# A change to a kernel

A Trainium2 kernel in raw Bass. Each change is traced through the code before it is run; then its result is given, and at the end why.

## The inputs

From the reference program:

~~~python
kernel_name = 'mk_xattn_ffn_d4_seqx_r8_f9d2dc'
~~~

The reference program's inputs, by name, type and shape:

~~~text
x: float32 [16, 128, 256]
ctx_2048: float32 [16, 128, 256]
fside_S2_0: float32 [128]
mask_SxS2_bc0: bool [128, 128]
mask_BxS2_bk0: bool [16, 128]
L0_xattn_Wq: float32 [256, 256]
L0_xattn_bq: float32 [256]
L0_xattn_Wk: float32 [64, 256]
L0_xattn_bk: float32 [64]
L0_xattn_Wv: float32 [64, 256]
L0_xattn_bv: float32 [64]
L0_xattn_Wo: float32 [256, 256]
L0_xattn_bo: float32 [256]
L0_ffn_w_gate: float32 [1024, 256]
L0_ffn_w_up: float32 [1024, 256]
L0_ffn_w_down: float32 [256, 1024]
L1_xattn_k: float32 [16, 256]
L1_ffn_w_norm: float32 [256]
L1_ffn_w_router: float32 [256, 32]
L1_ffn_w_gate: float32 [32, 256, 176]
L1_ffn_w_up: float32 [32, 256, 176]
L1_ffn_w_down: float32 [32, 176, 256]
L1_ffn_sw_gate: float32 [256, 704]
L1_ffn_sw_up: float32 [256, 704]
L1_ffn_sw_down: float32 [704, 256]
L1_ffn_w_shared_gate: float32 [256, 1]
L2_xattn_Wq: float32 [256, 256]
L2_xattn_Wk: float32 [64, 256]
L2_xattn_Wv: float32 [64, 256]
L2_xattn_Wfc: float32 [256, 256]
L2_xattn_bfc: float32 [256]
L2_ffn_Wr: float32 [16, 256]
L2_ffn_bias: float32 [16]
L2_ffn_Wg: float32 [16, 256, 128]
L2_ffn_Wu: float32 [16, 256, 128]
L2_ffn_Wd: float32 [16, 128, 256]
L2_ffn_sWg: float32 [256, 128]
L2_ffn_sWu: float32 [256, 128]
L2_ffn_sWd: float32 [128, 256]
L3_ffn_gate_kernel: float32 [256, 8]
L3_ffn_wi_0: float32 [8, 256, 256]
L3_ffn_wi_1: float32 [8, 256, 256]
L3_ffn_wo: float32 [8, 256, 256]
~~~

## The kernel

This version passes the check below. Parts that the changes do not touch are left out, as marked.

~~~python
from contextlib import ExitStack, contextmanager
import numpy as np
import concourse.bass as bass
from concourse import mybir
P = 128
B = 16
T = B * P
D = 256
KC = D // P
H, HD = 32, 8
G = 8
R = H // G
# ... lines 13 to 53 left out
def after(t, n):
    return not isinstance(t, int) or t >= n
def ahead(t, n, total=B):
    return not isinstance(t, int) or t + n < total
# ... lines 58 to 64 left out
class Core:
# ... lines 66 to 95 left out
    def sb(self, name, shape, dt=F32, ctx=None):
        return (ctx or self.ctx).enter_context(self.nc.sbuf_tensor(name, shape, dt))
    def ps(self, name, shape, dt=F32, ctx=None):
        return (ctx or self.ctx).enter_context(self.nc.psum_tensor(name, shape, dt))
    def sem(self, name, ctx):
        s = ctx.enter_context(self.nc.semaphore(name))
        self.stage_sems.append(s.num)
        return s
# ... lines 104 to 118 left out
def finish_stats(dve, core):
# ... lines 120 to 123 left out
    dve.tensor_scalar(core.var_eps[:, :], core.stats[:, :, 1], LN_EPS, None, ALU.add)
def all_rstd(pool, core, done):
    pool.tensor_tensor(core.rstd[:, :], core.var_eps[:, :], core.minus_half[:, :], ALU.pow).then_inc(done, 1)
def normalise(dve, core, out, b):
    return dve.tensor_scalar(out, core.xt(b), core.stats[:, bass.ds(b, 1), 0], core.rstd[:, bass.ds(b, 1)],
                             ALU.subtract, ALU.mult)
def load_inputs(core):
    nc, dram = core.nc, core.dram
    with core.stage() as st:
        const = core.sem("load_const", st)
        x_in = [core.sem(f"x_in{n}", st) for n in range(B // X_PART)]
# ... lines 135 to 159 left out
        def _(dve):
            dve.wait_ge(const, 8)
            dve.tensor_reduce(core.head_of_row[:, :], band[:, :, :].rearrange("p g r -> p r g"), AX.X, ALU.add)
            dve.tensor_reduce(core.odd_head_of_row[:, :], band[:, :, :].rearrange("p g (odd two) -> p odd g two", two=2),
                              AX.XY, ALU.add)
# ... lines 165 to 183 left out
def hold_experts(core, name, ctx):
    E, FE = EXPERTS[name]
# ... lines 186 to 188 left out
def load_experts(core, sp, name):
    w_gu_all, w_d_all = core.experts[name]
    E = EXPERTS[name][0]
# ... lines 192 to 194 left out
def gqa_attention(core, name, w, masked):
    nc, dram = core.nc, core.dram
    with core.stage() as st:
        def sb(n, shape, dt=F32):
            return core.sb(f"{name}_{n}", shape, dt, st)
        def sem(n):
            return core.sem(f"{name}_{n}", st)
# ... lines 202 to 211 left out
        xn = sb("xn", [P, D])
# ... lines 213 to 228 left out
        (w_in, const_done, mask_done, xn_done, xnT_put, xnT_done, qk_put, qk_done,
         k_spread, v_put, v_done, s_put, max_done, exp_done, t_put, t_done, pv_put, o_done, r_put, attn_done,
         a_put, a_done, y_put, y_read) = (sem(n) for n in (
# ... lines 232 to 234 left out
        ctx_in = [sem(f"ctx_in{u}") for u in range(2)]
        n_loads = 10 if masked else 5
        rstd_done = sem("rstd_done")
# ... lines 238 to 263 left out
        def _(pool):
            all_rstd(pool, core, rstd_done)
# ... lines 266 to 275 left out
            def spread(b, u):
                if after(b, 2):
                    pool.wait_ge(s_put, b * G - G)
                if masked:
                    pool.tensor_tensor(mask[u][:, :], pair_neg[:, :], pad_neg[:, bass.ds(b * P, P)], ALU.add)\
# ... lines 281 to 289 left out
        def _(dve):
            def xn_of(b):
                if after(b, 1):
                    dve.wait_ge(xnT_put, b)
                normalise(dve, core, xn[:, :], b).then_inc(xn_done, 1)
            def values(b, u):
# ... lines 296 to 299 left out
                if masked:
                    dve.tensor_tensor(v_aug[u][:, :, 0:HD], psv, bias_v[:, :].rearrange("p (g d) -> p g d", g=G),
                                      ALU.add).then_inc(v_done, 1)
                else:
                    dve.tensor_copy(v_aug[u][:, :, 0:HD], psv).then_inc(v_done, 1)
            def find_max(b, c, j):
                n = b * G + 4 * c + j
                dve.wait_ge(s_put, n + 1)
                dve.tensor_reduce(neg_max[:, j, :], ps_s[j][:, :].rearrange("p (r k) -> p r k", r=R),
                                  AX.X, ALU.max, negate=True).then_inc(max_done, 1)
            def copy_probT(b, c, j):
                n = b * G + 4 * c + j
                dve.wait_ge(t_put, n + 1)
                if after(b, 1) and j == 0:
                    dve.wait_ge(pv_put, b * 2 + c - 1)
                dve.tensor_copy(probT[4 * c + j][:, :], ps_t[j % 2][:, :]).then_inc(t_done, 1)
            def weigh(b, u, c):
                dve.wait_ge(r_put, b * 2 + c + 1)
                o = ps_o[:, :].rearrange("p (r g e) -> p r g e", r=R, g=4)
                dve.reciprocal(recip[:, :, :], o[:, :, :, HD])
                dve.drain()
                if c == 0 and after(b, 2):
                    dve.wait_ge(a_put, b - 1)
                dve.tensor_tensor(attn[u][:, c * P:c * P + P].rearrange("p (g r d) -> p r g d", g=4, r=R),
                                  o[:, :, :, 0:HD], recip[:, :, :].unsqueeze(3).broadcast_to([P, R, 4, HD]),
                                  ALU.mult).then_inc(attn_done, 1)
            def add_to_x(b):
                dve.wait_ge(y_put, b + 1)
                dve.tensor_tensor(y_sb[:, :], ps_io[:, D:2 * D], bias_o[:, :], ALU.add).then_inc(y_read, 1)
                dve.drain()
                dve.tensor_tensor(core.xt(b), core.xt(b), y_sb[:, :], ALU.add)
                dve.drain()
                row_stats(dve, core, b)
            def batch(b, u):
                for c in range(2):
                    if c == 0 and ahead(b, 1):
                        xn_of(b + 1)
                    for j in range(4):
                        find_max(b, c, j)
                    before = (b, 0) if c else (b - 1, 1)
                    if c or after(b, 1):
                        copy_probT(*before, 0)
                        copy_probT(*before, 1)
                    if c == 0 and after(b, 2):
                        add_to_x(b - 2)
                    if c or after(b, 1):
                        copy_probT(*before, 2)
                        copy_probT(*before, 3)
                    if c == 1 and ahead(b, 1):
                        values(b + 1, 1 - u)
                    if after(b, 1):
                        weigh(b - 1, 1 - u, c)
            dve.wait_ge(rstd_done, 1)
            xn_of(0)
# ... lines 354 to 357 left out
            for j in range(4):
                copy_probT(B - 1, 1, j)
            weigh(B - 1, 1, 0)
            add_to_x(B - 2)
            weigh(B - 1, 1, 1)
            add_to_x(B - 1)
            finish_stats(dve, core)
        @block.scalar
        def _(act):
# ... lines 367 to 372 left out
            def copy_qk(b, u):
# ... lines 374 to 378 left out
                for n, (to, bias) in enumerate(((kT, "k"), (qT[u], "q"))):
                    for c in range(KC):
                        src = ps_io[:, (KC - KC * n + c) * P:(KC - KC * n + c + 1) * P]
                        if masked:
                            act.activation(to[:, c, :], src, ACT.Identity,
                                           bias=(bias_q if bias == "q" else bias_k)[:, c:c + 1]).then_inc(qk_done, 1)
                        else:
                            act.activation(to[:, c, :], src, ACT.Copy).then_inc(qk_done, 1)
            def exps(b, c, j):
                n = b * G + 4 * c + j
                act.wait_ge(max_done, n + 1)
                if after(b, 1):
                    act.wait_ge(t_put, n - 7)
                for r in range(R):
                    last = act.activation(prob[4 * c + j][:, r * P:r * P + P], ps_s[j][:, r * P:r * P + P], ACT.Exp,
                                          bias=neg_max[:, j, r:r + 1])
                last.then_inc(exp_done, 1)
# ... lines 396 to 406 left out
            def batch(b, u):
                for c in range(2):
                    exps(b, c, 0)
                    exps(b, c, 1)
                    if c == 1 and ahead(b, 1):
# ... lines 412 to 414 left out
                    exps(b, c, 2)
                    exps(b, c, 3)
                    if after(b, 1):
                        copy_o(b - 1, c)
                    if c == 0 and ahead(b, 1):
# ... lines 420 to 429 left out
        def _(pe):
            def turn_xn(b):
# ... lines 432 to 434 left out
                elif b:
                    pe.wait_ge(v_done, b)
                for c in range(KC):
                    last = pe.transpose(ps_io[:, c * P:c * P + P], xn[:, c * P:c * P + P], core.ident[:, :])
# ... lines 439 to 453 left out
            def scores(b, c, u):
                if masked:
                    if c == 0:
                        pe.wait_ge(mask_done, b + 1)
                    for j in range(4):
                        if c or after(b, 1):
                            pe.wait_ge(exp_done, b * G + 4 * c + j - 3)
                        pe.matmul(ps_s[j][:, :].rearrange("p (r k) -> p r k", r=R), core.identb[:, :],
                                  mask[u][:, :].unsqueeze(1).broadcast_to([P, R, P]), start=True, stop=False)
                pe.wait_ge(k_spread, b * 2 + c + 1)
                for j in range(4):
                    rows = slice(32 * j, 32 * j + 32)
                    if not masked and (c or after(b, 1)):
                        pe.wait_ge(exp_done, b * G + 4 * c + j - 3)
                    pe.matmul(ps_s[j][:, :], qT[u][rows, c, :], k_head[u][rows, c, :, :].rearrange("p r k -> p (r k)"),
                              start=not masked, stop=True).then_inc(s_put, 1)
            def turn_prob(b, c, j):
                n = b * G + 4 * c + j
                pe.wait_ge(exp_done, n + 1)
                if c or j >= 2 or after(b, 1):
                    pe.wait_ge(t_done, n - 1)
                for r in range(R):
                    last = pe.transpose(ps_t[j % 2][:, r * P:r * P + P], prob[4 * c + j][:, r * P:r * P + P],
                                        core.ident[:, :])
                last.then_inc(t_put, 1)
            def weigh_values(b, c, u):
                pe.wait_ge(t_done, b * G + 4 * c + 4)
                if c == 0:
                    pe.wait_ge(v_done, b + 1)
                if c or after(b, 1):
                    pe.wait_ge(attn_done, b * 2 + c)
                for j in range(4):
                    last = pe.matmul(ps_o[32 * j:32 * j + 32, :], v_aug[u][:, 4 * c + j, :], probT[4 * c + j][:, :],
                                     start=True, stop=True)
                last.then_inc(pv_put, 1)
            def turn_o(b, c):
                pe.wait_ge(o_done, b * 2 + c + 1)
                for r in range(R):
                    last = pe.transpose(ps_o[:, r * P:r * P + P], o_sb[c][:, r * P:r * P + P], core.ident[:, :])
                last.then_inc(r_put, 1)
            def turn_attn(b, u):
                pe.wait_ge(attn_done, b * 2 + 2)
                if not ahead(b, 2):
                    pe.wait_ge(y_read, b)
                else:
                    pe.wait_ge(v_done, b + 3)
                for c in range(KC):
                    last = pe.transpose(ps_io[:, c * P:c * P + P], attn[u][:, c * P:c * P + P], core.ident[:, :])
                last.then_inc(a_put, 1)
# ... lines 503 to 507 left out
            def batch(b, u):
                for c in range(2):
                    scores(b, c, u)
                    if c == 0 and after(b, 2):
                        turn_attn(b - 2, u)
                    if c == 1 and ahead(b, 1):
                        project_qk(b + 1, 1 - u)
                    before = (b, 0) if c else (b - 1, 1)
                    if c or after(b, 1):
                        turn_prob(*before, 0)
                        turn_prob(*before, 1)
                    if after(b, 1):
                        weigh_values(b - 1, c, 1 - u)
                    if c == 0 and after(b, 2):
                        project_out(b - 2)
                    if c == 1 and ahead(b, 1):
                        project_v(b + 1, 1 - u)
                    if c or after(b, 1):
                        turn_prob(*before, 2)
                        turn_prob(*before, 3)
                    if c == 0 and ahead(b, 1):
                        turn_xn(b + 1)
                    if after(b, 1):
                        turn_o(b - 1, c)
# ... lines 532 to 536 left out
            for j in range(4):
                turn_prob(B - 1, 1, j)
            weigh_values(B - 1, 0, 1)
            turn_o(B - 1, 0)
            turn_attn(B - 2, 0)
            project_out(B - 2)
            weigh_values(B - 1, 1, 1)
            turn_o(B - 1, 1)
            turn_attn(B - 1, 1)
            project_out(B - 1)
def channel_attention(core, name):
    nc, dram = core.nc, core.dram
    CH, CD = 8, 16
    with core.stage() as st:
        def sb(n, shape, dt=F32):
            return core.sb(f"{name}_{n}", shape, dt, st)
        def sem(n):
            return core.sem(f"{name}_{n}", st)
        ctxT = [sb(f"ctxT{u}", [P, KC, P]) for u in range(2)]
        ctx = [sb(f"ctx{u}", [P, D]) for u in range(2)]
        xn = [sb(f"xn{u}", [P, D]) for u in range(2)]
# ... lines 558 to 569 left out
        (const_done, xn_done, q_spread, v_done, s_put, max_done, exp_done, t_put, t_done_v, t_done_a, pv_put, o_done,
         r_put, attn_done, a_put, x_done) = (sem(n) for n in (
             "const_done", "xn_done", "q_spread", "v_done", "s_put", "max_done", "exp_done", "t_put",
             "t_done_v", "t_done_a", "pv_put", "o_done", "r_put", "attn_done", "a_put", "x_done"))
        ctx_in = [sem(f"ctx_in{u}") for u in range(2)]
        rstd_done = sem("rstd_done")
# ... lines 576 to 594 left out
        def _(pool):
            all_rstd(pool, core, rstd_done)
# ... lines 597 to 601 left out
            def spread(b, u):
# ... lines 603 to 605 left out
                pool.tensor_tensor(q_head[u][:, :, :], xn[u][:, :].unsqueeze(1).broadcast_to([P, 2, D]),
# ... lines 607 to 610 left out
        def _(dve):
            def xn_of(b, u):
                if after(b, 2):
                    dve.wait_ge(q_spread, b - 1)
                normalise(dve, core, xn[u][:, :], b).then_inc(xn_done, 1)
            def find_max(b, c, j):
                dve.wait_ge(s_put, b * CH + 4 * c + j + 1)
                dve.tensor_reduce(neg_max[:, j, :], ps_s[j][:, :].rearrange("p (r k) -> p r k", r=2),
                                  AX.X, ALU.max, negate=True).then_inc(max_done, 1)
            def copy_probT(b, c, j):
                dve.wait_ge(t_put, b * CH + 4 * c + j + 1)
                if after(b, 1):
                    dve.wait_ge(pv_put, b * 2 + c - 1)
                dve.tensor_copy(probT[4 * c + j][:, :], ps_t[j % 2][:, :]).then_inc(t_done_v, 1)
            def weigh(b, u, c):
                dve.wait_ge(r_put, b * 2 + c + 1)
                o = ps_o[:, :].rearrange("p (m h e) -> p m h e", m=2, h=4)
                dve.reciprocal(recip[:, :, :], o[:, :, :, CD])
                dve.drain()
                if c == 0 and after(b, 2):
                    dve.wait_ge(a_put, b - 1)
                out = attn[u][:, :, :].rearrange("p m (h two d) -> p m h two d", two=2, d=CD)
                dve.tensor_tensor(out[:, :, :, c, :], o[:, :, :, 0:CD],
                                  recip[:, :, :].unsqueeze(3).broadcast_to([P, 2, 4, CD]), ALU.mult).then_inc(attn_done, 1)
            def add_to_x(b):
                dve.wait_ge(a_put, b + 1)
# ... lines 637 to 666 stand in the diff
        @block.scalar
        def _(act):
            def values(b, u):
                ctx_loaded(act, b, u)
                if after(b, 2):
                    act.wait_ge(pv_put, b * 2 - 2)
                act.activation(v_aug[u][:, :, :, 0:CD], ctxT[u][:, :, :].rearrange("p c (h d) -> p c h d", h=CH),
                               ACT.Copy).then_inc(v_done, 1)
            def exps(b, c, j):
                n = b * CH + 4 * c + j
                act.wait_ge(max_done, n + 1)
                if after(b, 1):
                    act.wait_ge(t_put, n - 7)
                for m in range(2):
                    last = act.activation(prob[4 * c + j][:, m * D:m * D + D], ps_s[j][:, m * D:m * D + D], ACT.Exp,
                                          bias=neg_max[:, j, m:m + 1])
                last.then_inc(exp_done, 1)
            def copy_probT(b, c, j):
                act.wait_ge(t_put, b * CH + 4 * c + j + 1)
                if after(b, 1):
                    act.wait_ge(pv_put, b * 2 + c - 1)
                act.activation(probT[4 * c + j][:, :], ps_t[j % 2][:, :], ACT.Copy).then_inc(t_done_a, 1)
            def copy_o(b, c):
                act.wait_ge(pv_put, b * 2 + c + 1)
                if after(b, 1):
                    act.wait_ge(r_put, b * 2 + c - 1)
                act.activation(o_sb[c][:, :], ps_o[:, :], ACT.Copy).then_inc(o_done, 1)
            def batch(b, u):
# ... lines 695 to 707 stand in the diff
                        values(b + 1, 1 - u)
            act.wait_ge(const_done, 4)
            values(0, 0)
            over_tiles(act, batch)
            copy_probT(B - 1, 1, 0)
            copy_probT(B - 1, 1, 2)
            copy_o(B - 1, 0)
            copy_o(B - 1, 1)
        @block.tensor
        def _(pe):
            def scores(b, c, u):
                if c == 0:
                    ctx_loaded(pe, b, u)
                    pe.wait_ge(q_spread, b + 1)
                for m in range(2):
                    for j in range(4):
                        rows = slice(32 * j, 32 * j + 32)
                        if m == 0 and (c or after(b, 1)):
                            pe.wait_ge(exp_done, b * CH + 4 * c + j - 3)
                        mm = pe.matmul(ps_s[j][:, m * D:m * D + D], q_head[u][rows, c, m * P:m * P + P], ctx[u][rows, :],
                                       start=True, stop=True)
                        if m:
                            mm.then_inc(s_put, 1)
            def turn_prob(b, c, j):
                n = b * CH + 4 * c + j
                pe.wait_ge(exp_done, n + 1)
                if c or j >= 2 or after(b, 1):
                    pe.wait_ge((t_done_a, t_done_v)[j % 2], b * 4 + 2 * c + j // 2)
                for m in range(2):
                    for k in range(2):
                        last = pe.transpose(ps_t[j % 2][:, k * D + m * P:k * D + m * P + P],
                                            prob[4 * c + j][:, m * D + k * P:m * D + k * P + P], core.ident[:, :])
                last.then_inc(t_put, 1)
            def weigh_values(b, c, u):
                pe.wait_ge(t_done_a, b * 4 + 2 * c + 2)
                pe.wait_ge(t_done_v, b * 4 + 2 * c + 2)
                if c == 0:
                    pe.wait_ge(v_done, b + 1)
                if c or after(b, 1):
                    pe.wait_ge(attn_done, b * 2 + c)
                for k in range(2):
                    for j in range(4):
                        last = pe.matmul(ps_o[32 * j:32 * j + 32, :], v_aug[u][:, k, 2 * j + c, :],
                                         probT[4 * c + j][:, k * D:k * D + D], start=(k == 0), stop=(k == 1))
                last.then_inc(pv_put, 1)
            def turn_o(b, c):
                pe.wait_ge(o_done, b * 2 + c + 1)
                for m in range(2):
                    last = pe.transpose(ps_o[:, m * P:m * P + P], o_sb[c][:, m * P:m * P + P], core.ident[:, :])
                last.then_inc(r_put, 1)
            def turn_attn(b, u):
                pe.wait_ge(attn_done, b * 2 + 2)
                if after(b, 1):
                    pe.wait_ge(x_done, b)
                for m in range(2):
# ... lines 763 to 789 stand in the diff
MAGIC = 1.5 * 2.0 ** 23
def hadamard_ffn(core, name):
    nc, dram = core.nc, core.dram
    with core.stage() as st:
        def sb(n, shape, dt=F32):
            return core.sb(f"{name}_{n}", shape, dt, st)
        def sem(n):
            return core.sem(f"{name}_{n}", st)
        raw = core.ffn_raw
        wq = [sb(f"w_int{n}", [P, KC * FF], BF16) for n in range(3)]
        gate_w, up_w = (wq[n][:, :].rearrange("p (c f) -> p c f", c=KC) for n in range(2))
        down_w = wq[2][:, :].rearrange("p (c f) -> p c f", c=NF)
        had = core.had
        ones = sb("ones", [P, P])
        magic = sb("magic", [P, 1])
# ... lines 805 to 810 stand in the diff
        b_max, b_rec = sb("b_max", [P, 1]), sb("b_rec", [P, 1])
        b_deq = [sb(f"b_deq{u}", [P, 1]) for u in range(2)]
        gate = sb("gate", [P, FF])
        prod = [sb(f"prod{u}", [P, FF]) for u in range(2)]
        fly = sb("fly", [P, FF])
        mixed = [sb(f"mixed{u}", [P, FF]) for u in range(2)]
        mixedT = sb("mixedT", [P, FF])
# ... lines 818 to 824 left out
        ps_f = core.ps(f"{name}_ps_f", [P, FF], F32, st)
        ps_hqT = ps_q[:, 0:D].bitcast(BF16)
        ps_xqT = ps_q[:, 0:P].bitcast(BF16)
        ps_y = ps_q[:, D:2 * D]
        (const_done, sum_done, mean_put, scale_done, w_rounded, w_done, xq_done, deq_done, xqT_put, xqT_done, gate_put,
         up_put, silu_done, prod_done, mixed_done, mixT_put, mixT_done, had_put, b_scale, round_done, hq_done,
         hqT_put, hqT_done, y_put, x_done) = (sem(n) for n in (
# ... lines 832 to 838 stand in the diff
            all_rstd(pool, core, rstd_done)
            pool.memset(ones[:, :], 1.0).then_inc(const_done, 1)
            pool.memset(magic[:, :], MAGIC).then_inc(const_done, 1)
            def butterflies(t, u):
                pool.wait_ge(prod_done, t + 1)
                if after(t, 2):
                    pool.wait_ge(mixT_put, t - 1)
                for n, (src, dst) in enumerate(((prod[u], fly), (fly, prod[u]), (prod[u], mixed[u]))):
# ... lines 847 to 849 left out
                    pool.tensor_tensor(o[:, :, 0, :], v[:, :, 0, :], v[:, :, 1, :], ALU.add)
                    last = pool.tensor_tensor(o[:, :, 1, :], v[:, :, 0, :], v[:, :, 1, :], ALU.subtract)
# ... lines 852 to 854 left out
        def _(dve):
            def scale_weights():
                for n in range(3):
                    dve.wait_ge(core.ffn_in[n], 16)
                    dve.tensor_reduce(w_sum[:, n:n + 1], raw[n][:, :], AX.X, ALU.add, apply_absolute_value=True)\
                       .then_inc(sum_done, 1)
                dve.wait_ge(mean_put, 1)
                dve.tensor_scalar(w_mean[:, :], ps_f[:, 0:3], 1.0 / (D * FF), 1e-5, ALU.mult, ALU.max)
                dve.drain()
                dve.reciprocal(w_scale[:, :], w_mean[:, :]).then_inc(scale_done, 1)
            def clip_weights():
                for n in range(3):
                    dve.wait_ge(w_rounded, n + 1)
# ... lines 868 to 874 stand in the diff
                dve.tensor_reduce(a_max[:, :], xn[:, :], AX.X, ALU.max, apply_absolute_value=True)
# ... lines 876 to 892 stand in the diff
                if after(t, 2):
                    dve.wait_ge(mixed_done, t - 1)
                dve.scalar_tensor_tensor(out=prod[u][:, :], in0=ps_u[:, :], scalar=deq[u][:, 1:2], in1=gate[:, :],
                                         op0=ALU.mult, op1=ALU.mult).then_inc(prod_done, 1)
            def scale_h(t, u):
                dve.wait_ge(had_put, t + 1)
                dve.tensor_reduce(b_max[:, :], ps_f[:, :], AX.X, ALU.max, apply_absolute_value=True)
# ... lines 900 to 903 left out
                dve.reciprocal(b_rec[:, :], b_max[:, :]).then_inc(b_scale, 1)
            def quantise_h(t):
                dve.wait_ge(round_done, t + 1)
                if after(t, 1):
                    dve.wait_ge(hqT_put, 2 * t)
                dve.tensor_scalar(hq[:, :], rounded[:, :], MAGIC, 127.0, ALU.subtract, ALU.min).then_inc(hq_done, 1)
            def add_to_x(t, u):
                dve.wait_ge(y_put, t + 1)
                dve.scalar_tensor_tensor(out=core.xt(t), in0=ps_y, scalar=b_deq[u][:, :], in1=core.xt(t),
                                         op0=ALU.mult, op1=ALU.add).then_inc(x_done, 1)
                dve.drain()
# ... lines 915 to 934 stand in the diff
            finish_stats(dve, core)
        @block.scalar
        def _(act):
            def copy_xqT(t, u):
                act.wait_ge(xqT_put, t + 1)
# ... lines 940 to 945 stand in the diff
                if after(t, 1):
                    act.wait_ge(prod_done, t)
                act.activation(gate[:, :], ps_g[:, :], ACT.Silu, scale=deq[u][:, 0:1]).then_inc(silu_done, 1)
            def copy_mixedT(t, half):
                act.wait_ge(mixT_put, 2 * t + half + 1)
                if after(t, 1) and half == 0:
                    act.wait_ge(had_put, t)
                act.activation(mixedT[:, half * W4:half * W4 + W4], ps_t[:, :], ACT.Copy).then_inc(mixT_done, 1)
            def round_h(t):
# ... lines 955 to 957 left out
                act.activation(rounded[:, :], ps_f[:, :], ACT.Identity, bias=magic[:, :], scale=b_rec[:, :])\
# ... lines 959 to 964 left out
            def tile(t, u):
                copy_mixedT(t, 0)
                copy_mixedT(t, 1)
                if ahead(t, 2):
                    silu(t + 2, u)
                if after(t, 1):
# ... lines 971 to 976 stand in the diff
            act.wait_ge(scale_done, 1)
# ... lines 978 to 986 stand in the diff
            copy_hqT(B - 1, 0)
            copy_hqT(B - 1, 1)
        @block.tensor
        def _(pe):
            def turn_xq(t, u):
                pe.wait_ge(xq_done, t + 1)
                if after(t, 1):
                    pe.wait_ge(xqT_done, t)
                if after(t, 4):
                    pe.wait_ge(hqT_done, 2 * t - 6)
                for c in range(KC):
                    last = pe.transpose(ps_xqT[:, c * P:c * P + P], xq[:, c * P:c * P + P], core.identb[:, :])
# ... lines 999 to 1028 left out
            def turn_hq(t, half):
                if half == 0:
# ... lines 1031 to 1033 left out
                    if ahead(t, 3):
# ... lines 1035 to 1041 left out
            def down(t):
                pe.wait_ge(hqT_done, 2 * t + 2)
                if ahead(t, 4):
# ... lines 1045 to 1048 left out
            def tile(t, u):
                for half in range(2):
                    turn_mixed(t, u, half)
                    if ahead(t, 2):
# ... lines 1053 to 1057 left out
                if ahead(t, 3):
# ... lines 1059 to 1077 left out
def gated_long_conv(core, name):
# ... lines 1079 to 1081 left out
    with core.stage() as st:
        def sb(n, shape, dt=F32, c=st):
            return core.sb(f"{name}_{n}", shape, dt, c)
        def sem(n):
            return core.sem(f"{name}_{n}", st)
# ... lines 1087 to 1089 left out
        (xn_done, xnT_put, xnT_done, kv_done, tap_done, y_put, z_done, fold_done, gated, sum_put, skipped,
         out_put, x_done) = (sem(n) for n in (
             "xn_done", "xnT_put", "xnT_done", "kv_done", "tap_done", "y_put", "z_done", "fold_done",
             "gated", "sum_put", "skipped", "out_put", "x_done"))
        ctx_in = [sem(f"ctx_in{r}") for r in range(RING)]
        rstd_done = sem("rstd_done")
        with ExitStack() as ph:
            xn = [sb(f"xn{u}", [P, D], F32, ph) for u in range(2)]
# ... lines 1098 to 1111 left out
            def _(pool):
                all_rstd(pool, core, rstd_done)
            @block.vector
            def _(dve):
                dve.wait_ge(rstd_done, 1)
                dve.wait_ge(core.conv_in, 64)
                def gate(b, r):
# ... lines 1119 to 1121 left out
                    normalise(dve, core, xn[u][:, :], b).then_inc(xn_done, 1)
                    dve.drain()
                    dve.wait_ge(ctx_in[r], (b - r) * (16 // RING) + 16)
                    dve.scalar_tensor_tensor(out=part[u][:, :], in0=xn[u][:, :], scalar=core.skip[:, :],
                                             in1=ctx[r][:, :], op0=ALU.mult, op1=ALU.mult).then_inc(gated, 1)
                def add_skip(b, r):
# ... lines 1128 to 1131 left out
                    dve.tensor_tensor(core.xt(b), core.xt(b), part[u][:, :], ALU.add).then_inc(skipped, 1)
                    dve.drain()
                def tile(b, r):
                    if ahead(b, 1):
# ... lines 1136 to 1147 left out
            def _(pe):
                def tile(b, u):
# ... lines 1150 to 1152 left out
                    for c in range(KC):
                        last = pe.transpose(ps[u][:, c * P:c * P + P], xn[u][:, c * P:c * P + P], core.ident[:, :])
# ... lines 1155 to 1161 left out
        with ExitStack() as ph:
# ... lines 1163 to 1204 left out
            def _(dve):
                dve.wait_ge(core.conv_in, 64)
                def gate(h, u):
# ... lines 1208 to 1215 left out
                    for c in range(KC):
                        dve.wait_ge(z_done, h * 2 + c + 1)
                        dve.tensor_reduce(outT[:, c, :, bass.ds(h * N8, N8)],
                                          z[c][:, :].rearrange("p (b j i) -> p b j i", b=B, i=N8), AX.X, ALU.add)\
                           .then_inc(fold_done, 1)
                over_tiles(dve, gate, NH)
        with ExitStack() as ph:
# ... lines 1223 to 1225 left out
            def _(dve):
                for b in range(B):
                    dve.wait_ge(out_put, b + 1)
                    dve.tensor_tensor(core.xt(b), core.xt(b), ps[b % 2][:, 0:D], ALU.add).then_inc(x_done, 1)
# ... lines 1230 to 1241 left out
def moe_ffn(core, name, E, K, FE, capacity=None, shared=0, rms=False, biased=False, renorm=False, top_softmax=False,
# ... lines 1243 to 1250 left out
    with core.stage() as st:
        def sb(n, shape, dt=F32):
            return core.sb(f"{name}_{n}", shape, dt, st)
        def sem(n):
            return core.sem(f"{name}_{n}", st)
# ... lines 1256 to 1266 left out
        before, onesb = sb("before", [P, P], BF16), sb("onesb", [P, P], BF16)
# ... lines 1268 to 1296 left out
        if biased:
            bias = sb("bias", [P, E])
        if rms:
            norm_w = sb("norm_w", [P, D])
            xn, rms_f = sb("xn", [P, D]), sb("rms_f", [P, B])
# ... lines 1302 to 1315 left out
        (w_in, sw_in, const_done, row_done, xT_put, xT_done,
         l_put, l_done, max_done, e_done, chosen_done, place_put, counted, owner_done, tile_marked, row_marked, tokens_put, tokens_done, from_done, gate_e,
         sg_put, s_silu, s_early_mul, s_mul, sd_put, sd_done, in_turned, in_copied, gu_put, e_silu, e_mul, h_turned,
         h_copied, yd_put, y_copied, added) = (sem(n) for n in (
# ... lines 1320 to 1325 left out
        row_out = sem("row_out")
        gu_in, down_in = ([sem(f"{n}{r}") for r in range(RING)] for n in ("gu_in", "down_in"))
        y_out = [sem(f"y_out{r}") for r in range(RING)]
# ... lines 1329 to 1335 left out
        rstd_done = sem("rstd_done")
# ... lines 1337 to 1344 left out
        def _(sp):
            sp.dma_start(router[:, :, :], dram[f"{name}_router"]).then_inc(w_in, 16)
            if biased:
                sp.dma_start(bias[:, :], dram[f"{name}_bias"].partition_broadcast(P)).then_inc(w_in, 16)
# ... lines 1349 to 1392 left out
        def _(pool):
            all_rstd(pool, core, rstd_done)
            if rms:
                pool.wait_ge(rstd_done, 1)
# ... lines 1397 to 1400 left out
                pool.tensor_scalar(rms_f[:, :], rms_f[:, :], 1e-6, 1.0, ALU.add, ALU.mult)
                pool.drain()
                pool.tensor_tensor(rms_f[:, :], rms_f[:, :], core.minus_half[:, :], ALU.pow).then_inc(rstd_done, 1)
            pool.iota(expert[:, :], [[1, E]], base=0, channel_multiplier=0, allow_small_or_imprecise_dtypes=True)\
                .then_inc(const_done, 1)
            pool.memset(before[:, :], 1.0).then_inc(const_done, 1)
            pool.memset(onesb[:, :], 1.0).then_inc(const_done, 1)
            pool.wait_ge(const_done, 3)
            pool.affine_select(out=before[:, :], in_=before[:, :], compare_op=ALU.is_gt, fill=0.0, base=0,
# ... lines 1410 to 1447 left out
        def _(dve):
            dve.memset(chosen[:, 0:B, :], 0.0)
            dve.wait_ge(rstd_done, 2 if rms else 1)
            dve.wait_ge(w_in, 16 * n_loads)
            def row(t, r):
                if rms:
                    dve.drain()
                if rms:
                    normalise(dve, core, xn[:, :], t)
                    dve.drain()
                    dve.tensor_tensor(core.xt(t), core.xt(t), xn[:, :], ALU.add)
                    dve.scalar_tensor_tensor(out=row_of_tile(t), in0=xn[:, :], scalar=rms_f[:, bass.ds(t, 1)],
# ... lines 1460 to 1462 left out
            def keep_logits(t, r):
                dve.wait_ge(l_put, t + 1)
                out = logit[:, bass.ds(t, 1), :].rearrange("p a e -> p (a e)")
                if biased:
                    dve.tensor_tensor(out, ps_r[r % 2][:, 0:NL], bias[:, :], ALU.add).then_inc(l_done, 1)
                else:
                    dve.tensor_copy(out, ps_r[r % 2][:, 0:NL]).then_inc(l_done, 1)
            def tile(t, r):
                if ahead(t, 2):
# ... lines 1472 to 1480 left out
            else:
# ... lines 1482 to 1484 left out
                dve.tensor_tensor(prob[:, :, :], logits, red[:, :].unsqueeze(2).broadcast_to([P, B, E]), ALU.subtract)\
                   .then_inc(max_done, 1)
                dve.wait_ge(e_done, 1)
                dve.tensor_reduce(red[:, :], prob[:, :, :], AX.X, ALU.add)
                dve.drain()
                dve.reciprocal(red[:, :], red[:, :])
# ... lines 1491 to 1506 left out
            with nc.allow_low_precision(reason="zeros and ones"):
                dve.tensor_reduce(chosen[:, B:, :], onehot[:, :, :, :].rearrange("p t k e -> p t e k"), AX.X, ALU.add)\
                   .then_inc(chosen_done, 1)
            if top_softmax:
                dve.tensor_tensor(weight[:, :, :], top[:, :, 0:K], top[:, :, 0:1].broadcast_to([P, B, K]), ALU.subtract)\
# ... lines 1512 to 1516 left out
            if top_softmax or renorm:
                dve.tensor_reduce(red[:, :], source, AX.X, ALU.add)
                dve.drain()
                if renorm:
                    dve.tensor_scalar(red[:, :], red[:, :], 1e-9, None, ALU.add)
                    dve.drain()
                dve.reciprocal(red[:, :], red[:, :])
                dve.drain()
                dve.tensor_tensor(weight[:, :, :], source, red[:, :].unsqueeze(2).broadcast_to([P, B, K]), ALU.mult)
            if rms:
                dve.wait_ge(gate_e, 1)
                dve.tensor_scalar(gate_f[:, :], gate_f[:, :], 1.0, None, ALU.add)
                dve.drain()
                dve.reciprocal(gate_f[:, :], gate_f[:, :])
# ... lines 1531 to 1533 left out
            else:
                dve.wait_ge(counted, 1)
                dve.tensor_scalar(tiles[:, :], ps_l[:, 0:E], 127.0, 1.0 / P, ALU.add, ALU.mult)
                dve.drain()
                dve.tensor_scalar(tiles[:, :], tiles[:, :], 1.0 / 256 - 0.5, MAGIC, ALU.add, ALU.add)
                dve.drain()
                dve.tensor_scalar(tiles[:, :], tiles[:, :], MAGIC, None, ALU.subtract)
                dve.drain()
                dve.tensor_tensor_scan(ends[:, :], ones_e[:, :], tiles[:, :], 0.0, ALU.mult, ALU.add)
                dve.drain()
                dve.tensor_tensor(base[:, :], ends[:, :], tiles[:, :], ALU.subtract)
# ... lines 1545 to 1548 left out
                dve.tensor_reduce(owner[:, :], past[:, :, :], AX.X, ALU.add)
                dve.drain()
                dve.tensor_scalar(owner_i[:, :], owner[:, :], float(E - 1), None, ALU.min).then_inc(owner_done, 1)
                dve.tensor_tensor(place[:, :, :], ps_p[:, 0:B * E].rearrange("p (t e) -> p t e", t=B),
                                  base[:, :].unsqueeze(1).broadcast_to([P, B, E]), ALU.add)
# ... lines 1554 to 1557 left out
            dve.tensor_reduce(spot[:, :, :], onehot[:, :, :, :], AX.X, ALU.add)
            dve.drain()
            if capacity:
# ... lines 1561 to 1564 left out
                dve.scalar_tensor_tensor(out=spot[:, :, :], in0=topf[:, :, 0:K], scalar=float(capacity),
                                         in1=spot2[:, :, :], op0=ALU.mult, op1=ALU.add)
                dve.drain()
                dve.tensor_scalar(flag[:, :, :], flag[:, :, :], -float(NT * P), float(NT * P), ALU.mult, ALU.add)
                dve.drain()
            dve.tensor_copy(from_slot[:, :, :], spot[:, :, :]).then_inc(from_done, 1)
            if capacity:
                dve.drain()
                dve.tensor_tensor(spot[:, :, :], spot[:, :, :], flag[:, :, :], ALU.add)
                dve.drain()
            dve.tensor_scalar(slot_tile[:, :, :], spot[:, :, :], 0.5 - P / 2, 1.0 / P, ALU.add, ALU.mult)
            dve.drain()
            dve.tensor_scalar(slot_tile[:, :, :], slot_tile[:, :, :], MAGIC, MAGIC, ALU.add, ALU.subtract)
            dve.drain()
            dve.scalar_tensor_tensor(out=slot_row[:, :, :], in0=slot_tile[:, :, :], scalar=-float(P),
                                     in1=spot[:, :, :], op0=ALU.mult, op1=ALU.add)
# ... lines 1581 to 1601 left out
            dve.scalar_tensor_tensor(out=tokens[:, :], in0=token_f[:, 0, :], scalar=float(P), in1=token_f[:, 1, :],
                                     op0=ALU.mult, op1=ALU.add).then_inc(tokens_done, 1)
# ... lines 1604 to 1610 left out
            def shared_add(t):
                dve.wait_ge(sd_put, t + 1)
                if rms:
                    dve.scalar_tensor_tensor(out=core.xt(t), in0=ps_r[t % 2][:, 0:D], scalar=gate_f[:, t:t + 1],
                                             in1=core.xt(t), op0=ALU.mult, op1=ALU.add).then_inc(sd_done, 1)
                else:
                    dve.tensor_tensor(core.xt(t), core.xt(t), ps_r[t % 2][:, 0:D], ALU.add).then_inc(sd_done, 1)
# ... lines 1618 to 1627 left out
            def expert_tile(j, r):
                if ahead(j, 1, NT):
# ... lines 1630 to 1640 left out
            def add_results(until):
                nonlocal with_results
                for t in range(with_results, until):
                    dve.wait_ge(got_in[t % RING], got_before + (t // RING + 1) * 16 * K)
                    for k in range(K):
                        last = dve.scalar_tensor_tensor(out=core.xt(t), in0=got[t % RING][:, k, :], scalar=weight[:, t, k:k + 1],
                                                        in1=core.xt(t), op0=ALU.mult, op1=ALU.add)
# ... lines 1648 to 1681 left out
        def _(act):
# ... lines 1683 to 1697 left out
            if rms:
                act.activation(gate_f[:, :], logit[:, :, E], ACT.Exp, scale=-1.0).then_inc(gate_e, 1)
# ... lines 1700 to 1712 left out
            def silu(j, u):
                act.wait_ge(gu_put, j + 1)
                if after(j, 2):
                    act.wait_ge(e_mul, j - 1)
                act.activation(act_sb[u][:, :], ps_g[u][:, 0:FE], ACT.Silu).then_inc(e_silu, 1)
# ... lines 1718 to 1723 left out
            def expert_tile(j, r):
                if ahead(j, 1, NT):
                    silu(j + 1, (r + 1) % 2)
                copy_h(j, r % 2)
                if ahead(j, 2, NT):
# ... lines 1729 to 1731 left out
            silu(0, 0)
# ... lines 1733 to 1742 left out
        def _(pe):
# ... lines 1744 to 1758 left out
            def tile(t, r):
                if ahead(t, 1):
# ... lines 1761 to 1766 left out
            def shared_gu(n):
# ... lines 1768 to 1771 left out
                elif n >= 2:
# ... lines 1773 to 1796 left out
            for d in range(B):
                last = pe.matmul(ps_p[:, 0:B * E], onesb[:, :] if d else before[:, :], flat[:, (B - d) * E:(2 * B - d) * E],
# ... lines 1799 to 1860 left out
            def expert_tile(j, r):
                if ahead(j, 1, NT):
                    gate_up(j + 1, (r + 1) % RING)
                turn_h(j, r % 2)
                if ahead(j, 2, NT):
# ... lines 1866 to 1980 left out
~~~

## The check

Each version is built for the chip and then run in the instruction-level simulator with its race detector on. The run must end, and the outputs must be finite and agree with the reference within bounds. A version can fail by a data race, a semaphore race, a deadlock, NaN or inf, wrong values, a read of memory that it has not written, or a refusal by the build. The simulator fills memory that was never written with NaN and refuses most reads of bytes that still belong to an earlier tile.

## Change 1, to the kernel above

~~~diff
--- before.py
+++ after.py
@@ -637,30 +637,36 @@
                 dve.tensor_tensor(core.xt(b), core.xt(b), ps_out[:, :], ALU.add).then_inc(x_done, 1)
                 dve.drain()
                 row_stats(dve, core, b)
+            def step(b, u, c):
+                find_max(b, c, 0)
+                find_max(b, c, 1)
+                if c:
+                    if after(b, 1):
+                        weigh(b - 1, 1 - u, 0)
+                elif after(b, 2):
+                    weigh(b - 2, u, 1)
+                find_max(b, c, 2)
+                before = (b, 0) if c else (b - 1, 1)
+                if c or after(b, 1):
+                    copy_probT(*before, 1)
+                find_max(b, c, 3)
+                if c or after(b, 1):
+                    copy_probT(*before, 3)
             def batch(b, u):
-                for c in range(2):
-                    if c == 0 and ahead(b, 1):
-                        xn_of(b + 1, 1 - u)
-                    find_max(b, c, 0)
-                    find_max(b, c, 1)
-                    before = (b, 0) if c else (b - 1, 1)
-                    if c or after(b, 1):
-                        copy_probT(*before, 1)
-                    find_max(b, c, 2)
-                    find_max(b, c, 3)
-                    if c == 0 and after(b, 2):
-                        add_to_x(b - 2)
-                    if c or after(b, 1):
-                        copy_probT(*before, 3)
-                    if after(b, 1):
-                        weigh(b - 1, 1 - u, c)
+                if ahead(b, 1):
+                    xn_of(b + 1, 1 - u)
+                step(b, u, 0)
+                if after(b, 2):
+                    add_to_x(b - 2)
+                step(b, u, 1)
             dve.wait_ge(rstd_done, 1)
             xn_of(0, 0)
             over_tiles(dve, batch)
+            weigh(B - 2, 0, 1)
             copy_probT(B - 1, 1, 1)
             copy_probT(B - 1, 1, 3)
+            add_to_x(B - 2)
             weigh(B - 1, 1, 0)
-            add_to_x(B - 2)
             weigh(B - 1, 1, 1)
             add_to_x(B - 1)
             finish_stats(dve, core)
@@ -695,13 +701,13 @@
                 for c in range(2):
                     before = (b, 0) if c else (b - 1, 1)
                     exps(b, c, 0)
+                    exps(b, c, 1)
                     if c or after(b, 1):
                         copy_probT(*before, 0)
-                    exps(b, c, 1)
                     exps(b, c, 2)
+                    exps(b, c, 3)
                     if c or after(b, 1):
                         copy_probT(*before, 2)
-                    exps(b, c, 3)
                     if after(b, 1):
                         copy_o(b - 1, c)
                     if c == 1 and ahead(b, 1):
@@ -763,27 +769,33 @@
                     last = pe.transpose(ps_out[:, m * P:m * P + P], attn[u][:, m, :], core.ident[:, :])
                 last.then_inc(a_put, 1)
             def batch(b, u):
-                for c in range(2):
-                    scores(b, c, u)
-                    if c == 0 and after(b, 2):
-                        turn_attn(b - 2, u)
-                    before = (b, 0) if c else (b - 1, 1)
-                    if c or after(b, 1):
-                        turn_prob(*before, 0)
-                        turn_prob(*before, 1)
-                    if after(b, 1):
-                        weigh_values(b - 1, c, 1 - u)
-                    if c or after(b, 1):
-                        turn_prob(*before, 2)
-                        turn_prob(*before, 3)
-                    if after(b, 1):
-                        turn_o(b - 1, c)
+                scores(b, 0, u)
+                if after(b, 2):
+                    turn_o(b - 2, 1)
+                if after(b, 1):
+                    turn_prob(b - 1, 1, 0)
+                    turn_prob(b - 1, 1, 1)
+                    weigh_values(b - 1, 0, 1 - u)
+                    turn_prob(b - 1, 1, 2)
+                    turn_prob(b - 1, 1, 3)
+                if after(b, 2):
+                    turn_attn(b - 2, u)
+                scores(b, 1, u)
+                if after(b, 1):
+                    turn_o(b - 1, 0)
+                turn_prob(b, 0, 0)
+                turn_prob(b, 0, 1)
+                if after(b, 1):
+                    weigh_values(b - 1, 1, 1 - u)
+                turn_prob(b, 0, 2)
+                turn_prob(b, 0, 3)
             over_tiles(pe, batch)
+            turn_o(B - 2, 1)
             for j in range(4):
                 turn_prob(B - 1, 1, j)
             weigh_values(B - 1, 0, 1)
+            turn_attn(B - 2, 0)
             turn_o(B - 1, 0)
-            turn_attn(B - 2, 0)
             weigh_values(B - 1, 1, 1)
             turn_o(B - 1, 1)
             turn_attn(B - 1, 1)
@@ -805,6 +817,7 @@
         w_sum, w_mean, w_scale = sb("w_sum", [P, 3]), sb("w_mean", [P, 3]), sb("w_scale", [P, 3])
         xn = sb("xn", [P, D])
         xq = sb("xq", [P, D], BF16)
+        xr = sb("xr", [P, D])
         xqT = [sb(f"xqT{u}", [P, KC, P], BF16) for u in range(2)]
         a_max, a_rec = sb("a_max", [P, 1]), sb("a_rec", [P, 1])
         deq = [sb(f"deq{u}", [P, 2]) for u in range(2)]
@@ -832,7 +845,7 @@
              "const_done", "sum_done", "mean_put", "scale_done", "w_rounded", "w_done", "xq_done", "deq_done", "xqT_put",
              "xqT_done", "gate_put", "up_put", "silu_done", "prod_done", "mixed_done", "mixT_put", "mixT_done",
              "had_put", "b_scale", "round_done", "hq_done", "hqT_put", "hqT_done", "y_put", "x_done"))
-        rstd_done = sem("rstd_done")
+        rstd_done, x_scaled, x_rounded = (sem(n) for n in ("rstd_done", "x_scaled", "x_rounded"))
         block = st.enter_context(nc.Block())
         @block.gpsimd
         def _(pool):
@@ -868,7 +881,7 @@
                     dve.tensor_scalar(raw[n][:, :], raw[n][:, :], MAGIC + 1.0, MAGIC - 1.0, ALU.min, ALU.max)
                     dve.drain()
                     dve.tensor_scalar(wq[n][:, :], raw[n][:, :], MAGIC, None, ALU.subtract).then_inc(w_done, 1)
-            def quantise_x(t, u):
+            def measure_x(t, u):
                 dve.drain()
                 normalise(dve, core, xn[:, :], t)
                 dve.drain()
@@ -876,17 +889,16 @@
                 dve.drain()
                 dve.tensor_scalar(a_max[:, :], a_max[:, :], 1e-5, 1.0 / 128, ALU.max, ALU.mult)
                 dve.drain()
-                dve.reciprocal(a_rec[:, :], a_max[:, :])
+                dve.reciprocal(a_rec[:, :], a_max[:, :]).then_inc(x_scaled, 1)
                 if after(t, 2):
                     dve.wait_ge(silu_done, t - 1)
                 dve.tensor_scalar(deq[u][:, :], w_mean[:, 0:2], a_max[:, :], None, ALU.mult)\
                    .then_inc(deq_done, 1)
-                dve.drain()
-                dve.tensor_scalar(xn[:, :], xn[:, :], a_rec[:, :], MAGIC, ALU.mult, ALU.add)
-                dve.drain()
+            def quantise_x(t):
+                dve.wait_ge(x_rounded, t + 1)
                 if after(t, 1):
                     dve.wait_ge(xqT_put, t)
-                dve.tensor_scalar(xq[:, :], xn[:, :], MAGIC, 127.0, ALU.subtract, ALU.min).then_inc(xq_done, 1)
+                dve.tensor_scalar(xq[:, :], xr[:, :], MAGIC, 127.0, ALU.subtract, ALU.min).then_inc(xq_done, 1)
             def gate_times_up(t, u):
                 dve.wait_ge(silu_done, t + 1)
                 dve.wait_ge(up_put, t + 1)
@@ -915,20 +927,25 @@
                 row_stats(dve, core, t)
             def tile(t, u):
                 if ahead(t, 3):
-                    quantise_x(t + 3, 1 - u)
+                    measure_x(t + 3, 1 - u)
                 if ahead(t, 2):
                     gate_times_up(t + 2, u)
+                if ahead(t, 3):
+                    quantise_x(t + 3)
                 scale_h(t, u)
                 if after(t, 1):
                     add_to_x(t - 1, 1 - u)
                 quantise_h(t)
             scale_weights()
             dve.wait_ge(rstd_done, 1)
-            quantise_x(0, 0)
-            quantise_x(1, 1)
+            measure_x(0, 0)
+            quantise_x(0)
+            measure_x(1, 1)
+            quantise_x(1)
             clip_weights()
             gate_times_up(0, 0)
-            quantise_x(2, 0)
+            measure_x(2, 0)
+            quantise_x(2)
             gate_times_up(1, 1)
             over_long_pipe(dve, tile)
             add_to_x(B - 1, 1)
@@ -940,6 +957,12 @@
                 if after(t, 2):
                     act.wait_ge(up_put, t - 1)
                 act.activation(xqT[u][:, :, :].rearrange("p c t -> p (c t)"), ps_xqT, ACT.Copy).then_inc(xqT_done, 1)
+            def round_x(t):
+                act.wait_ge(x_scaled, t + 1)
+                if after(t, 1):
+                    act.wait_ge(xq_done, t)
+                act.activation(xr[:, :], xn[:, :], ACT.Identity, bias=magic[:, :], scale=a_rec[:, :])\
+                    .then_inc(x_rounded, 1)
             def silu(t, u):
                 act.wait_ge(gate_put, t + 1)
                 act.wait_ge(deq_done, t + 1)
@@ -971,6 +994,7 @@
                     copy_hqT(t - 1, 0)
                     copy_hqT(t - 1, 1)
                 if ahead(t, 3):
+                    round_x(t + 3)
                     copy_xqT(t + 3, 1 - u)
                 round_h(t)
             act.wait_ge(const_done, 2)
@@ -978,9 +1002,12 @@
             for n in range(3):
                 act.activation(raw[n][:, :], raw[n][:, :], ACT.Identity, bias=magic[:, :], scale=w_scale[:, n:n + 1])\
                    .then_inc(w_rounded, 1)
+                if n < 2:
+                    round_x(n)
             copy_xqT(0, 0)
             copy_xqT(1, 1)
             silu(0, 0)
+            round_x(2)
             copy_xqT(2, 0)
             silu(1, 1)
             over_long_pipe(act, tile)
~~~

### Trace

1. Hunks, in order.
- Channel DVE: `weigh(.,1)` moves one half-batch later, `copy_probT` and `add_to_x` shift. Touches `ps_o`, `recip`, `attn`, `probT`, `ps_t`, `ps_out`; semaphores attn_done, t_done_v, x_done.
- Channel DVE tail: `weigh(B - 2, 0, 1)` added, `add_to_x(B - 2)` earlier.
- Channel ACT: copies 0 and 2 move behind exps 1 and 3.
- Channel PE: `turn_o` and `turn_attn` move; the tail follows.
- FFN: new `xr` [P, 256] fp32 (1 KiB per partition), semaphores x_scaled and x_rounded.
- FFN DVE: `quantise_x` splits into `measure_x` and `quantise_x`; `gate_times_up` runs between them.
- FFN ACT: `round_x` added in prologue and loop.

2. `ps_o` chain. Does the delayed weigh keep counter order? DVE issues weigh(0,0) at b=1 c=1, weigh(0,1) at b=2 c=0, weigh(1,0) at b=2 c=1. So attn_done still reaches 2b+c+1 after weigh(b,c). PE issues weigh_values(0,0), then turn_o(0,0), weigh_values(0,1), turn_o(0,1): pv_put and r_put keep their meaning. weigh_values(b-1,0) waits attn_done >= 2(b-1), which is weigh(b-2,1); weigh_values(b-1,1) waits 2b-1, which is weigh(b-1,0). Every overwrite of `ps_o` follows the read that it would destroy.

3. `o_sb` and copy_o. copy_o(b-1,1) waits `r_put` >= 2b-2, the count after turn_o(b-2,1). PE issues that right after scores(b,0). turn_o(b-2,1) needs o_done 2b-2, from ACT at the end of batch b-1. No circle.

4. First half of a middle batch, b=5. PE scores(5,0) needs exp_done up to 40, all of batch 4, which ACT finishes before its last copies there. DVE find_max(5,0,0) and (5,0,1) need only s_put. Then weigh(3,1) needs r_put 8, from turn_o(3,1), issued straight after scores(5,0). PE turn_prob(4,1,0) and (4,1,1) need finished exps and earlier t_done. weigh_values(4,0) needs attn_done 8, from weigh(3,1). turn_prob(4,1,2) needs t_done_a 19, ACT copy_probT(4,1,0), behind exps(5,0,0) and (5,0,1), whose maxima precede weigh on DVE. turn_prob(4,1,3) needs t_done_v 19, DVE copy_probT(4,1,1), after find_max 2. ACT exps(5,0,3) needs find_max(5,0,3), behind that same copy, whose transpose is already issued. Everything advances.

5. Second half, b=5. turn_attn(3) needs attn_done 8 and x_done 3, add_to_x(2) of batch 4. add_to_x(3) needs a_put 4, issued before scores(5,1). scores(5,1) needs exps(5,0,0..3), reached in step 4. turn_o(4,0) needs o_done 9: ACT copy_o(4,0) follows copy_probT(4,1,2), whose transpose is out. DVE weigh(4,0) needs r_put 9 before find_max(5,1,2); PE gives it right after scores. exps(5,1,3) needs t_put 40, turn_prob(4,1,3), first half. weigh_values(4,1) needs attn_done 9. Progress again.

6. Does `attn` or `probT` lose a guard? weigh(b,0) keeps `a_put` >= b-1, meaning turn_attn(b-2) is done. copy_probT keeps `pv_put` >= 2b+c-1, exactly weigh_values(b-1,c). `neg_max` is overwritten only after s_put, itself behind exp_done.

7. First trips: at b=0 PE runs scores(0,0), scores(0,1), turn_prob(0,0,0..3); the third needs t_done_a 1, ACT copy after exps(0,1,1). At b=1 weigh_values(0,0) has no attn wait, correctly, and `elif after(b, 2)` skips a weigh that does not exist.

8. Tail, B=16. PE turn_o(14,1) feeds weigh(14,1), first on DVE after the loop. attn_done becomes 30; weigh_values(15,0) waits 30. turn_attn(14) needs attn_done 30 and x_done 14, both reached. add_to_x(14) waits a_put 15, before weigh(15,0), which needs turn_o(15,0), issued just after turn_attn. The two orders match.

9. FFN operands. `round_x` reads xn, a_rec, magic and writes `xr`, all SBUF, in the same form as round_h. Both memsets precede `act.wait_ge(const_done, 2)`. x_scaled rides on the reciprocal writing a_rec; drains stand between it and normalise, so xn is complete too. In the Trainium skill's ScalarE page, scale and bias may be [128,1] pointers applied as one fused multiply-add; the single rounding differs from mult-then-add only at near-ties.

10. Reuse of xn, a_rec and xr. measure_x(t+1) always follows quantise_x(t), which waits `x_rounded` >= t+1, so ACT has finished reading. ACT rewrites xr only after `xq_done` >= t. quantise_x reads xr after ACT's completion increment; xq keeps `xqT_put` >= t.

11. Removed drains. Same-engine results need a fence: does gate_times_up lose one for `deq`? The skill's VectorE page warns that a [P,1] operand can be read stale. gate_times_up(t+2) reads deq[u] from measure_x(t+2), while measure_x(t+3), with several drains, stands between; at t=13, where `ahead(t, 3)` drops it, the drains of scale_h(12) stand between. In the prologue gate_times_up(1,1) reads deq[1] from measure_x(1), with measure_x(2)'s drains between. The fence remains.

12. FFN prologue. DVE measure_x(0) gives x_scaled 1; ACT, after scale_done, rounds raw[0], then round_x(0); DVE quantise_x(0). round_x(1) needs x_scaled 2 and xq_done 1, both next on DVE. The third weight rounding follows, so clip_weights gets w_rounded 3. silu(0,0) precedes round_x(2); DVE gate_times_up(0,0) precedes measure_x(2). quantise_x(2) gets x_rounded 3, then silu(1,1) follows with prod_done 1.

13. FFN loop, t=5. DVE measure_x(8) waits silu_done 7; gate_times_up(7) waits silu_done 8 and up_put 8; quantise_x(8) waits x_rounded 9. ACT: copy_mixedT(5), silu(7), copy_hqT(4), round_x(8), copy_xqT(8), round_h(5). Could PE need xq(8) before it issues gate or up for 7? Those lines are left out; the printed frame has `if ahead(t, 2):` inside the half loop, then `if ahead(t, 3):` after it, consistent with projections first. turn_xq(8) itself waits hqT_done 10, copy_hqT(4,1), already ahead of round_x(8). Nothing visible closes a cycle. Only one instruction site family increments each new semaphore, in order.

14. Space: 1 KiB more; the total cannot be formed. Last trips drop measure_x, round_x and quantise_x under the same `ahead(t, 3)`.

15. No fault found. The riskiest new access is ACT reading xn and a_rec while DVE moves on, closed by `dve.wait_ge(x_rounded, t + 1)`. The leftover risk is the unseen PE order in the FFN and SBUF room. The forecast is a pass.

Verdict before the run: it passes the check (chance of passing: 85 in 100).

### Result

The version passed the check. It also gave the right result on a Trainium2 chip.

## Why change 1 passed

A near version deadlocked:

~~~text
DeadlockException: Deadlock detected!
simulate(): machine quiescent with 7 timeline(s) still parked — deadlock:
  Core 0: PE waits for DVE, DVE waits for ACT, ACT waits for PE.
  The program has branches, so an instruction said to be still to come may never run.
  Core 0: PE is stuck at I-2802 (EventSemaphore, just before kernel.py:1025): l0f_xq_done (Sem158) is 2 and must be >= 3. DVE I-2254 (TensorScalarPtr, kernel.py:901) would add 1, but comes 3 instructions after I-2250, where DVE is stuck; 5 more instructions would add to it.
[cut]
~~~

From that version to this one:

~~~diff
--- before.py
+++ after.py
@@ -946,6 +946,6 @@
             gate_times_up(0, 0)
             measure_x(2, 0)
+            quantise_x(2)
             gate_times_up(1, 1)
-            quantise_x(2)
             over_long_pipe(dve, tile)
             add_to_x(B - 1, 1)
@@ -1009,6 +1009,6 @@
             silu(0, 0)
             round_x(2)
+            copy_xqT(2, 0)
             silu(1, 1)
-            copy_xqT(2, 0)
             over_long_pipe(act, tile)
             copy_hqT(B - 1, 0)
~~~

The change could most easily have broken in the FFN prologue, where quantising a tile now passes from DVE to ACT and back. DVE runs `measure_x(2, 0)`, `quantise_x(2)`, then `gate_times_up(1, 1)`. ACT runs `round_x(2)`, `copy_xqT(2, 0)`, then `silu(1, 1)`.

`round_x(2)` needs x_scaled 3 and xq_done 2. Both come from DVE before `quantise_x(2)`, and measure_x(2) itself needs only silu_done 1, which `silu(0, 0)` gives. So xq_done reaches 3 before either engine waits on tile 1's gate.

The near version put `gate_times_up(1, 1)` ahead of `quantise_x(2)`. PE stood at xq_done 2, needing 3, the wait of `turn_xq`. DVE was stuck at I-2250, 3 instructions before I-2254, which would have added 1. The message says that DVE waits for ACT and ACT for PE, most likely silu_done 2 and gate_put 2. PE's prologue lines are left out, but the message shows that it wants xq(2) before it gives what `silu(1, 1)` needs.

The deciding rule comes from the code and the message: DVE and ACT must each do their part of xq(2) before they wait on tile 1's gate. The change keeps the old kernel's order of those calls.

The trace in hindsight. The forecast was right. Step 1 names only `weigh(.,1)` as moving later, and `weigh(.,0)` moves later too, as step 2 shows. The counts recomputed in steps 2 to 8, 10, 12 and 13 agree with the code. Step 12 decided the case: it walks the very order that matters, quantise_x(2) before silu(1,1), but does not name gate_times_up(1,1) or say that PE wants xq(2) before tile 1's gate. Step 15 instead names ACT's read of xn as the riskiest access; that is truly closed by x_rounded, but the near version failed elsewhere. Step 13 rested on left-out PE lines, and step 14 on a space total that cannot be formed; the result settles both for this version, and the rounding change of step 9 stayed within bounds.

To carry over. When work on one engine is split into a round trip through another, walk the unrolled prologue separately from the loop: check that each engine issues what the third engine wants next before it waits on that engine's later product.
